# A change to a kernel

A Trainium2 kernel in raw Bass. Each change is traced through the code before it is run; then its result is given, and at the end why.

## The inputs

From the reference program:

~~~python
kernel_name = 'mk_seq_postln_d1_jaxref_r8_39c5bf'
~~~

The reference program's inputs, by name, type and shape:

~~~text
L0_attn_x: float32 [16, 256, 128]
L0_attn_Wg: float32 [128, 128]
L0_attn_bg: float32 [128]
L0_attn_Wv: float32 [128, 128]
L0_attn_bv: float32 [128]
L0_attn_Wo: float32 [128, 128]
L0_attn_bo: float32 [128]
L0_ffn_w_gate: float32 [352, 128]
L0_ffn_w_up: float32 [352, 128]
L0_ffn_w_down: float32 [128, 352]
~~~

## The kernel

This version passes the check below. Parts that the changes do not touch are left out, as marked.

~~~python
from contextlib import ExitStack
import concourse.bass as bass
from concourse import mybir
F32 = mybir.dt.float32
BF16 = mybir.dt.bfloat16
F16 = mybir.dt.float16
I32 = mybir.dt.int32
ALU = mybir.AluOpType
ACT = mybir.ActivationFunctionType
AX = mybir.AxisListType
P = 128
B, T, D = 16, 256, 128
NT = T // P
H = 16
HD = D // H
I = 352
QB = 16
XB = D // QB
HB = I // QB
KC = [(0, 128), (128, 128), (256, 96)]
PAIRS = H // 2
OW = HD + 1
VP = 32
HP = 3 * P
GROUPS = H // 4
GVR, YR, PR = 5, 4, 3
SCW = 384
ROUND = 1.5 * 2.0 ** 22
MASKED = -60000.0
KG = 32
ZS = 256.0
NUDGE = 1.0 + 2.0 ** -22
UNNUDGE = 1.0 - 2.0 ** -22
STEP, STEP_OFF = 2.0 ** 22, -4.0
LN_EPS = 1e-5
N2_LOW, N2_HIGH = 0.25, 1e30
FIRST, LAST = -3, B + 4
BATCH_STEPS = ("x^T psum", "x^T", "gv psum", "g", "v", "g*g", "|g|^2", "|g|")
HEAD_STEPS = ("gene", "norm", "value", "gene^T psum", "gene^T", "norm^T", "dot psum", "norms + 1e-8",
# ... lines 40 to 43 left out
TAIL_STEPS = ("attention^T psum", "attention^T", "projection psum", "x + projection", "y",
# ... lines 45 to 51 left out
BATCH_N, HEAD_N = len(BATCH_STEPS), len(HEAD_STEPS)
ALL_N = BATCH_N + H * HEAD_N + len(TAIL_STEPS)
def before(step, b, hd=None):
    if hd is not None:
        return b * ALL_N + 1 + hd * HEAD_N + (BATCH_N + HEAD_STEPS.index(step))
    if step in BATCH_STEPS:
        return b * ALL_N + 1 + BATCH_STEPS.index(step)
    return b * ALL_N + 1 + (BATCH_N + H * HEAD_N + TAIL_STEPS.index(step))
def need(eng, sem, n):
    if isinstance(n, int) and n <= 0:
        return
    eng.wait_ge(sem, n)
def layer(nc, x, x_turned, wgvT, WoT, bg, bv, bo, w_gate, w_up, w_down, out):
    with ExitStack() as ctx:
        def sb(name, shape, dt=F32):
            return ctx.enter_context(nc.sbuf_tensor(name, shape, dt))
        def ps(name, shape, dt=F32):
            return ctx.enter_context(nc.psum_tensor(name, shape, dt))
        def sem(name):
            return ctx.enter_context(nc.semaphore(name))
        identf = sb("identf", [P, P])
        ident16 = sb("ident16", [P, P], F16)
# ... lines 74 to 91 left out
        WQ = 6 * P + I
# ... lines 93 to 109 left out
        gh = sb("gh", [P, NT * H, HD])
        A16 = sb("A16", [P, NT * H, 4, HD], F16)
        Bf = sb("Bf", [P, NT * H, HD])
        B16 = sb("B16", [P, NT * H, 4, HD], F16)
        gw = sb("gw", [P, NT * H, HD])
        rs = sb("rs", [P, NT * H])
# ... lines 116 to 120 left out
        AT = sb("AT", [P, 2, 4, T], F16)
        BT = sb("BT", [P, 2, 4, T], F16)
# ... lines 123 to 155 left out
        mv2 = sb("mv2", [P, NT, 2])
        ve2 = sb("ve2", [P, NT])
        rstd2 = sb("rstd2", [P, NT])
        nm2 = sb("nm2", [P, NT])
        nb2 = sb("nb2", [P, NT])
        yo = sb("yo", [P, 2, NT, D])
        S = ps("S", [P, 3, 512])
        OT = ps("OT", [P, 512])
        WA = ps("WA", [P, 512])
        WB = ps("WB", [P, 512])
        WC = ps("WC", [P, 512])
        WD = ps("WD", [P, 512])
        WB16 = WB[:, :].bitcast(F16)
        ld_w = sem("ld_w")
        ld_b = sem("ld_b")
        ld_f = sem("ld_f")
        ld_x = [sem("ld_x0"), sem("ld_x1")]
        ld_r = [sem("ld_r0"), sem("ld_r1")]
        st_o = [sem("st_o0"), sem("st_o1")]
        c_pool = sem("c_pool")
        c_dve = sem("c_dve")
        s_setup = sem("s_setup")
        c_pe = sem("c_pe")
        s_gv = sem("s_gv")
        s_gvc = sem("s_gvc")
        s_gsq = sem("s_gsq")
        s_n2 = sem("s_n2")
        s_rn = sem("s_rn")
        s_gh = sem("s_gh")
        s_Ahi = sem("s_Ahi")
        s_Alo = sem("s_Alo")
        s_win = sem("s_win")
        s_fit = sem("s_fit")
        s_sum = sem("s_sum")
        s_Bhi = sem("s_Bhi")
        s_Blo = sem("s_Blo")
        s_A = sem("s_A")
        s_B = sem("s_B")
        s_AT = sem("s_AT")
        s_BT = sem("s_BT")
        s_far = sem("s_far")
        s_sc = sem("s_sc")
        s_exp = sem("s_exp")
        s_pv = sem("s_pv")
        s_ot = sem("s_ot")
        s_ob = sem("s_ob")
        s_on = sem("s_on")
        s_attn = sem("s_attn")
        s_aT = sem("s_aT")
        s_xac = sem("s_xac")
        s_wo = sem("s_wo")
        s_ln1 = sem("s_ln1")
        s_rs1 = sem("s_rs1")
        s_y1 = sem("s_y1")
# ... lines 210 to 276 left out
        def flag_set(eng):
            eng.wait_ge(s_flag, 1)
            return eng.value_load(flag[0:1, 0:1], min_val=0, max_val=1) == 1
        xv = x.rearrange("b (n p) d -> b p n d", p=P)
        ov = out.rearrange("b (n p) d -> b p n d", p=P)
        def settle(eng):
            eng.nop(nofuse=True)
        def live(x):
            return 0 <= x < B
        def b3(ap, q=QB):
            return ap.rearrange("p (b q) -> p b q", q=q)
        def bc(ap, n):
            return ap.rearrange("p (b a) -> p b a", a=1).to_broadcast([P, ap.shape[-1], n])
        def after_last(eng, *uses):
            for x, s_read, n in uses:
                if live(x):
                    eng.wait_ge(s_read, n)
                    return
        def gate_up_at(x, k):
            if k == 1 and x >= B - 3:
                return S[:, 0, 0:I], S[:, 1, 0:I]
            return WC[:, 0:I], WD[:, 0:I]
        def h_done(x):
            return NT * x + (2 if x < B - 3 else 1)
        def copied(t):
            return t if t <= B else t + 1
        def twice(t):
            return t[:, :, :].rearrange("p q (r d) -> p q r d", r=1).to_broadcast([P, NT * H, 2, HD])
# ... lines 305 to 307 left out
        def _(sp):
            sp.dma_start(xT[:, 0, :], x_turned[0]).then_inc(ld_x[0], 16)
            sp.dma_start(wgv[:, :], wgvT).then_inc(ld_w, 16)
            sp.dma_start(bgrow[:, :], bg.rearrange("(a n) -> a n", a=1)).then_inc(ld_w, 16)
            sp.dma_start(borow[:, :], bo.rearrange("(a n) -> a n", a=1)).then_inc(ld_b, 16)
            sp.dma_start(bvcol[:, :], bv.rearrange("(n a) -> n a", a=1)).then_inc(ld_b, 16)
            sp.dma_start(woT[:, :], WoT).then_inc(ld_b, 16)
            sp.dma_start(xT[:, 1, :], x_turned[1]).then_inc(ld_x[1], 16)
            sp.wait_ge(c_pool, 3)
            for n, w in enumerate((w_gate, w_up)):
                v = wf[:, n * 3 * P:(n + 1) * 3 * P].rearrange("p (c k) -> p c k", k=P)
                sp.dma_start(v[:, 0:2, :], w[0:2 * P].rearrange("(c p) k -> p c k", p=P)).then_inc(ld_f, 16)
                sp.dma_start(v[0:I - 2 * P, 2, :], w[2 * P:I]).then_inc(ld_f, 16)
            sp.dma_start(wf[:, 6 * P:WQ], w_down).then_inc(ld_f, 16)
            for t in range(FIRST, LAST + 2):
                if live(t + 3) and t + 3 >= 2:
                    need(sp, s_gv, t + 2)
                    sp.dma_start(xT[:, (t + 3) % 2, :], x_turned[t + 3]).then_inc(ld_x[(t + 3) % 2], 16)
                if live(t):
                    need(sp, s_ln1, 5 * (t - 2) + 1)
                    sp.dma_start(x_res[:, t % 2], xv[t]).then_inc(ld_r[t % 2], 16)
                if live(t - 5):
                    sp.wait_ge(s_yo, NT * (t - 5) + NT)
                    sp.dma_start(ov[t - 5], yo[:, (t - 5) % 2]).then_inc(st_o[(t - 5) % 2], 16)
            for k in range(2):
                sp.wait_ge(st_o[k], 16 * B // 2)
            with sp.If(flag_set(sp)):
                with sp.Fori(0, B) as b:
                    sp.wait_ge(r_step, before("x^T psum", b))
                    settle(sp)
                    sp.dma_start(r_x[:, :, :], xv[b]).then_inc(r_load, 16)
                    sp.wait_ge(r_step, before("out 1", b) + 1)
                    settle(sp)
                    sp.dma_start(ov[b], r_y1[:, :, :]).then_inc(r_store, 16)
                    sp.wait_ge(r_store, 16 * (b + 1))
                    settle(sp)
        @block.gpsimd
        def _(pool):
# ... lines 346 to 355 left out
            def band(m, fill):
                for k, sign in ((0, 1), (1, -1), (2, 1)):
                    blk = m[:, k * P:(k + 1) * P]
                    pool.affine_select(out=blk, in_=blk, compare_op=ALU.is_ge, fill=fill, base=0,
                                       pattern=[[sign, P]], channel_multiplier=-sign).then_inc(c_pool, 1)
            band(win16, 0.0)
            pool.wait_ge(c_pool, 6)
            pool.tensor_copy(ident16[:, :], identf[:, :]).then_inc(c_pool, 1)
            pool.memset(ones16[:, :], 1.0).then_inc(c_pool, 1)
            pool.memset(bias16[:, :], 0.0).then_inc(c_pool, 1)
# ... lines 366 to 375 left out
            def values_rest():
                pool.memset(gv[:, 2:GVR, :, H - 1:2 * H, OW:VP], 0.0).then_inc(c_pool, 1)
# ... lines 378 to 392 left out
            def newton(x):
                y0 = rn[:, :]
                pool.wait_ge(s_n2, 3 * x + 3)
                sd = seed[:, :].bitcast(F32)
                for k in range(3):
                    src = sd if k == 0 else y0
                    if k:
                        pool.wait_ge(s_rn, 12 * x + 4 * k)
                    else:
                        need(pool, s_gh, x)
                    pool.tensor_tensor(nt0[:, :], src, src, ALU.mult).then_inc(s_rn, 1)
                    pool.wait_ge(s_rn, 12 * x + 4 * k + 1)
                    pool.tensor_tensor(nt0[:, :], nt0[:, :], n2[:, x, :], ALU.mult).then_inc(s_rn, 1)
                    pool.wait_ge(s_rn, 12 * x + 4 * k + 2)
                    settle(pool)
                    pool.tensor_scalar(nt0[:, :], nt0[:, :], -0.5, 1.5, ALU.mult, ALU.add).then_inc(s_rn, 1)
                    pool.wait_ge(s_rn, 12 * x + 4 * k + 3)
                    pool.tensor_tensor(y0, nt0[:, :], src, ALU.mult).then_inc(s_rn, 1)
            def h_over_scale(x, k):
                if k == 0:
                    pool.wait_ge(s_hs, 3 * x + 3)
                    need(pool, s_hn, NT * x)
                    pool.tensor_scalar(hrn[:, :, :].rearrange("p n b -> p (n b)"), hr[:, :], -UNNUDGE, 1.0,
                                       ALU.mult, ALU.mult).then_inc(s_hrn, 1)
                pool.wait_ge(s_hrn, x + 1)
                need(pool, s_hr, 2 * (NT * (x - 1) + k) + 2)
                pool.tensor_tensor(b3(hn[:, k]), b3(h[:, k]), bc(hrn[:, k], QB), ALU.mult).then_inc(s_hn, 1)
            def h_times_scale(x, k):
                pool.wait_ge(s_hr, 2 * (NT * x + k) + 2)
                need(pool, s_hqT, NT * (x - 1) + k + 1)
                pool.tensor_tensor(b3(hq[:, k, 0:I]), b3(hm[:, k]), bc(hs[:, k], QB), ALU.mult).then_inc(s_hq, 1)
            def rstd(x, mv, ve, r, nm, nb, s_in, n_in, s_out):
                pool.wait_ge(s_in, n_in)
                settle(pool)
                pool.tensor_scalar(ve[:, :], mv[:, :, 1], 1.0, LN_EPS, ALU.mult, ALU.add).then_inc(s_out, 1)
                pool.tensor_scalar(nm[:, :], mv[:, :, 0], -1.0, 1.0, ALU.mult, ALU.mult).then_inc(s_out, 1)
                pool.wait_ge(s_out, 4 * x + 1)
                pool.tensor_tensor(r[:, :], ve[:, :], mhalf[:, 0:NT], ALU.pow).then_inc(s_out, 1)
                pool.wait_ge(s_out, 4 * x + 3)
                pool.tensor_tensor(nb[:, :], nm[:, :], r[:, :], ALU.mult).then_inc(s_out, 1)
            for t in range(FIRST, LAST + 1):
                if live(t + 2):
                    newton(t + 2)
                if live(t + 1):
                    pool.wait_ge(s_fit, 8 * (t + 1) + 8)
                    need(pool, s_B, t + 1)
                    pool.tensor_copy(B16[:, :, 0:3:2, :], twice(Bf)).then_inc(s_Bhi, 1)
                if live(t - 2) and t != B + 1:
                    rstd(t - 2, mv1, ve1, rstd1, nm1, nb1, s_ln1, 5 * (t - 2) + 5, s_rs1)
                if live(t + 2):
                    pool.wait_ge(s_gh, t + 3)
                    need(pool, s_A, t + 2)
                    pool.tensor_copy(A16[:, :, 0:2, :], twice(gh)).then_inc(s_Ahi, 1)
                if t == -2:
                    values_rest()
                if t == -1:
                    bias_rows()
                if live(t - 3):
                    h_over_scale(t - 3, 0)
                    h_over_scale(t - 3, 1)
                    h_times_scale(t - 3, 0)
                if t == B:
                    rstd(B - 1, mv1, ve1, rstd1, nm1, nb1, s_ln1, 5 * B, s_rs1)
                if live(t - 4):
                    rstd(t - 4, mv2, ve2, rstd2, nm2, nb2, s_ln2, 5 * (t - 4) + 5, s_rs2)
# ... lines 458 to 474 left out
        def _(act):
            def exps(x, p):
                if not live(x):
                    return
                group = GROUPS * x + p // 2
                need(act, s_pv, group - PR + 1)
                for k in range(2):
                    hd = 2 * p + k
                    act.wait_ge(s_sc, H * x + hd + 1)
                    act.activation(Pm[:, group % PR, hd % 4, :], S[:, (H * x + hd) % 3, 0:SCW],
                                   ACT.Exp, scale=1.0 / ZS).then_inc(s_exp, 1)
            def ln_apply(yy, r, nb, dst, s_done):
                for k in range(NT):
                    act.activation(dst[:, k, :], yy[:, k, :], ACT.Identity, bias=nb[:, k:k + 1],
                                   scale=r[:, k:k + 1]).then_inc(s_done, 1)
            def values_out(x, half):
                act.wait_ge(s_pv, GROUPS * x + 2 * half + 2)
                need(act, s_ob, x)
                act.activation(OTs[:, half, :], OT[:, 0:T], ACT.Copy).then_inc(s_ot, 1)
            def step_of_h(x, k):
                if x == 0 and k == 0:
                    act.wait_ge(s_off, 1)
                act.wait_ge(s_hn, NT * x + k + 1)
                act.activation(hu[:, k], hn[:, k], ACT.Abs, bias=off[:, :], scale=STEP).then_inc(s_hu, 1)
            def apply_1(t):
                act.wait_ge(s_rs1, 4 * (t - 2) + 4)
                need(act, s_ln2, 5 * (t - 2 - YR) + 1)
                need(act, s_xq, 9 * (t - 2 - YR) + 4)
                ln_apply(y, rstd1, nb1, y1[:, (t - 2) % YR], s_y1)
            def tanh(x, k):
                act.wait_ge(s_gu, NT * x + k + 1)
                need(act, s_hh, NT * x + k - 1)
                act.activation(th[:, k, :], gate_up_at(x, k)[0], ACT.Tanh, scale=0.5).then_inc(s_th, 1)
            for t in range(FIRST, LAST + 1):
                if t > 0:
                    exps(t, 0)
                if t == B + 1:
                    apply_1(t)
                if live(t - 3):
                    tanh(t - 3, 1)
                if t > 0:
                    exps(t, 1)
                if live(t - 1):
                    values_out(t - 1, 1)
                if live(t + 1):
                    act.wait_ge(s_A, t + 2)
                    need(act, s_sc, H * t)
                    act.activation(AT[:, (t + 1) % 2].rearrange("p c t -> p (c t)"), WB16, ACT.Copy).then_inc(s_AT, 1)
                exps(t, 2)
                if live(t - 2) and t != B + 1:
                    apply_1(t)
                exps(t, 3)
                if live(t - 4):
                    for k, bank in enumerate((WC, WD if t <= B else S[:, 2])):
                        act.wait_ge(s_hqT, NT * (t - 4) + k + 1)
                        need(act, s_dn, t - 4)
                        act.activation(hqT[:, k, :], bank[:, 0:HP], ACT.Copy).then_inc(s_hqTc, 1)
                exps(t, 4)
                if live(t - 3):
                    step_of_h(t - 3, 0)
                if live(t + 1):
                    act.wait_ge(s_B, t + 2)
                    act.activation(BT[:, (t + 1) % 2].rearrange("p c t -> p (c t)"), WB16, ACT.Copy).then_inc(s_BT, 1)
                if live(t - 3):
                    step_of_h(t - 3, 1)
                exps(t, 5)
                if t == B:
                    act.wait_ge(s_aT, t)
                    need(act, s_wo, t - 1)
                    act.activation(xaT[:, 0:T], WC[:, 0:T], ACT.Copy).then_inc(s_xac, 1)
                    act.wait_ge(s_xqT, t - 1)
                    need(act, s_gu, NT * (t - 2))
                    act.activation(xaT[:, T:2 * T], WC[:, T:2 * T], ACT.Copy).then_inc(s_xac, 1)
                elif live(t - 1) or live(t - 2):
                    c0, c1 = 0 if live(t - 1) else T, 2 * T if live(t - 2) else T
# ... lines 550 to 554 left out
                    need(act, s_gu, NT * (min(t - 3, B - 1) + 1))
                    act.activation(xaT[:, c0:c1], WC[:, c0:c1], ACT.Copy).then_inc(s_xac, 1)
                if t == -1:
                    act.wait_ge(s_far, 3 * (P // KG - 1))
                    exps(0, 0)
                if live(t + 3):
# ... lines 561 to 568 left out
                    act.activation(gv[:, x % GVR, :, :, 0:HD].rearrange("p n h d -> p (n h) d"),
                                   WA[:, :].rearrange("p (q d) -> p q d", d=HD), ACT.Copy).then_inc(s_gvc, 1)
                if live(t):
                    values_out(t, 0)
# ... lines 573 to 595 left out
        def _(pe):
            def biases():
                pe.wait_ge(ld_b, 16 * 3)
                pe.wait_ge(c_dve, 1)
                pe.matmul(WC[:, 0:D], onesf[0:1, :], bgrow[:, :], start=True, stop=True)
                pe.matmul(WC[:, D:2 * D], bvrep[:, :], woT[:, :], start=True, stop=False)
                pe.matmul(WC[:, D:2 * D], onesf[0:1, :], borow[:, :], start=False, stop=True).then_inc(c_pe, 1)
            def turn_gate_up_weights():
                pe.wait_ge(c_dve, 11)
                for n, bank in ((0, WC), (1, WD)):
                    for c, (k0, kn) in enumerate(KC):
                        src = wf[0:kn, (3 * n + c) * P:(3 * n + c + 1) * P]
                        i = pe.transpose(bank[:, k0:k0 + kn], src, identf[0:kn, 0:kn])
                i.then_inc(c_pe, 1)
            def turn_down_weights():
                pe.wait_ge(c_dve, 13)
                for c, (k0, kn) in enumerate(KC):
                    i = pe.transpose(WD[0:kn, c * P:(c + 1) * P], wf[:, 6 * P + k0:6 * P + k0 + kn], identf[:, :])
                i.then_inc(c_pe, 1)
            pe.wait_ge(c_pool, 1)
            pe.wait_ge(ld_w, 16 * 2)
            def scores(x, p):
                if not live(x):
                    return
                if p == 0:
                    pe.wait_ge(s_AT, x + 1)
                    pe.wait_ge(s_BT, x + 1)
                need(pe, s_exp, H * x + 2 * p - 1)
                pair = [(2 * p + k, (H * x + 2 * p + k) % 3) for k in range(2)]
                for kt in range(NT):
                    for hd, bank in pair:
                        r, c = 32 * (hd % 4), hd // 4
                        for k0 in range(0, P, KG):
                            at, n = (k0, P + KG) if kt == 0 else (T + k0, P - k0)
                            q = kt * P + k0
                            pe.matmul(S[k0:k0 + KG, bank, at:at + n], AT[r:r + 32, x % 2, c, q:q + KG],
                                      BT[r:r + 32, x % 2, c, q:q + n], start=(kt == 0), stop=False)
                near = mask16[:, :].rearrange("p (b c) -> p b c", c=P)
                for n, (hd, bank) in enumerate(pair):
                    m = 32 * (hd % 4)
                    for k0 in range(0, P, KG):
                        i = pe.matmul(S[k0:k0 + KG, bank, 0:SCW].rearrange("p (b c) -> p b c", c=P)[:, :, k0:k0 + KG],
                                      ident16[m:m + KG, m:m + KG], near[m:m + KG, :, m:m + KG],
                                      start=False, stop=True)
                    i.then_inc(s_sc, 1)
            def values(x, c):
                if not live(x):
                    return
                if c == 0:
                    pe.wait_ge(s_gvc, x + 1)
                    if x == 0:
                        pe.wait_ge(c_pool, 23)
                pe.wait_ge(s_exp, H * x + 4 * c + 4)
                if c % 2 == 0:
                    need(pe, s_ot, 2 * x + c // 2)
                for kt, (q0, q1) in enumerate(((0, T), (T, SCW))):
                    for g in range(4):
                        at = VP * (2 * H * (NT * (x % GVR) + kt) + H + 4 * c + g) - OW * (c % 2)
                        i = pe.matmul(OT[VP * g:VP * (g + 1), T - (q1 - q0):T], gv_flat[:, at:at + VP],
                                      Pm[:, (GROUPS * x + c) % PR, g, q0:q1],
                                      start=(kt == 0 and c % 2 == 0), stop=(kt == 1 and c % 2 == 1))
                i.then_inc(s_pv, 1)
            def values_back(x):
                after_last(pe, (x + 2, s_fit, 8 * (x + 2) + 5))
                after_last(pe, (x + 3, s_gvc, x + 4))
                need(pe, s_attn, x)
                pe.wait_ge(s_ot, 2 * x + 2)
                for n in range(NT):
                    for half in range(2):
                        o = (n * H + 8 * half) * OW
                        i = pe.matmul(WA[:, o:o + 8 * OW], OTs[:, half, n * P:(n + 1) * P],
                                      pick[:, :, :, :].rearrange("p c g e -> p (c g e)"), start=True, stop=True)
                i.then_inc(s_ob, 1)
            def project(t):
                after_last(pe, (t + 2, s_fit, 8 * (t + 2) + 1), (t + 1, s_BT, t + 2),
                           (t - 2, s_ln1, 5 * (t - 2) + 1))
                pe.wait_ge(s_xac, t)
                for k in range(NT):
                    pe.matmul(WB[:, k * D:(k + 1) * D], xaT[:, k * P:(k + 1) * P], woT[:, :],
                              start=(k == 0), stop=False)
                pe.matmul(WB[:, 0:T].rearrange("p (n d) -> p n d", n=NT), ones16[:, :],
                          bias16[:, D:2 * D].rearrange("p (a d) -> p a d", a=1).to_broadcast([P, NT, D]),
                          start=False, stop=True).then_inc(s_wo, 1)
            def gate_up(x, k, g, u):
                lhs = xaT[:, T + k * P:T + (k + 1) * P]
                pe.matmul(g, lhs, wguT[:, 0:I], start=True, stop=True)
                pe.matmul(u, lhs, wguT[:, I:2 * I], start=True, stop=True).then_inc(s_gu, 1)
            def turn16(src, s_done):
                for c in range(4):
                    for n in range(NT):
                        i = pe.transpose(WB16[:, c * T + n * P:c * T + (n + 1) * P], src[:, n * H + 4 * c:n * H + 4 * c + 4].rearrange("p h r d -> p (h r d)"),
                                         ident16[:, :])
                i.then_inc(s_done, 1)
            for t in range(FIRST, LAST + 1):
                if t > 0:
                    scores(t, 0)
                if live(t - 3):
                    if t < B:
                        pe.wait_ge(s_h, NT * (t - 3) + 1)
                    else:
                        pe.wait_ge(s_exp, H * B)
                        if t > B:
                            pe.wait_ge(s_h, NT * (t - 4) + 2)
                    gate_up(t - 3, 1, *gate_up_at(t - 3, 1))
                if t == 2:
                    turn_gate_up_weights()
                if t > 0:
                    scores(t, 1)
                values(t - 1, 3)
                if live(t + 1):
                    after_last(pe, (t - 2, s_ln1, 5 * (t - 2) + 1), (t + 1, s_fit, 8 * (t + 1) + 1))
                    pe.wait_ge(s_Alo, t + 2)
                    if t == -1:
                        pe.wait_ge(c_pool, 9)
                    turn16(A16, s_A)
                scores(t, 2)
                if live(t - 4):
                    after_last(pe, (t - 3, s_h, h_done(t - 3)))
                    for k, bank in enumerate((WC, WD if t <= B else S[:, 2])):
                        pe.wait_ge(s_hq, NT * (t - 4) + k + 1)
                        for n in range(3):
                            i = pe.transpose(bank[:, n * P:(n + 1) * P], hq[:, k, n * P:(n + 1) * P], identf[:, :])
                        i.then_inc(s_hqT, 1)
                scores(t, 3)
                if live(t + 1):
                    pe.wait_ge(s_AT, t + 2)
                    pe.wait_ge(s_Blo, t + 2)
                    turn16(B16, s_B)
                if live(t - 1):
                    values_back(t - 1)
                values(t, 0)
                if t == 2:
                    turn_down_weights()
                scores(t, 4)
                if live(t - 4):
                    for k in range(NT):
                        pe.wait_ge(s_hqTc, NT * (t - 4) + (k + 1 if t > B else NT))
                        for n, (k0, kn) in enumerate(KC):
                            i = pe.matmul(WD[:, k * D:(k + 1) * D], hqT[0:kn, k, n * P:(n + 1) * P], wdT[0:kn, n, :],
                                          start=(n == 0), stop=(n == 2))
# ... lines 736 to 742 left out
                if live(t - 1):
                    after_last(pe, *wc_last)
                    pe.wait_ge(s_attn, t)
                    for k in range(NT):
# ... lines 747 to 751 left out
                if live(t - 2):
                    after_last(pe, *wc_last)
                    pe.wait_ge(s_xq, 9 * (t - 2) + 9)
                    for k in range(NT):
                        i = pe.transpose(WC[:, T + k * P:T + (k + 1) * P], xm[:, k * D:(k + 1) * D], identf[:, :])
                    i.then_inc(s_xqT, 1)
                if live(t + 3):
                    after_last(pe, (t - 1, s_attn, t), (t + 1, s_fit, 8 * (t + 1) + 5), (t + 2, s_gvc, t + 3))
                    pe.wait_ge(ld_x[(t + 3) % 2], 16 * ((t + 3) // 2 + 1))
                    for k in range(NT):
# ... lines 762 to 764 left out
                    if t < 0:
                        pe.matmul(genes, onesf[0:1, :], bgrow[:, :].rearrange("p (a d) -> p a d", a=1)
                                  .to_broadcast([1, NT, D]), start=False, stop=True).then_inc(s_gv, 1)
                    else:
                        if t == 0:
                            pe.wait_ge(c_pool, 30)
                        pe.matmul(genes, ones16[:, :],
                                  bias16[:, 0:D].rearrange("p (a d) -> p a d", a=1).to_broadcast([P, NT, D]),
                                  start=False, stop=True).then_inc(s_gv, 1)
                    if t == -3:
                        biases()
                if live(t + 2):
                    after_last(pe, (t + 1, s_BT, t + 2), (t - 2, s_ln1, 5 * (t - 2) + 1))
                    pe.wait_ge(s_Alo, t + 3)
                    if t == -2:
                        pe.wait_ge(c_pool, 9)
                    for qt, blks in ((0, ((0, 0),)), (1, ((1, 0), (2, 1)))):
                        todo = [(blk, kt, r) for blk, kt in blks for r in (0, 2)]
                        for n, (blk, kt, r) in enumerate(todo):
                            i = pe.matmul(WB[:, qt * D:(qt + 1) * D], win16[:, blk * P:(blk + 1) * P],
                                          A16[:, kt * H:(kt + 1) * H, r, :], start=(n == 0), stop=(n == len(todo) - 1))
                    i.then_inc(s_win, 1)
                values(t, 1)
                scores(t, 6)
                if live(t - 2):
                    if t == 2:
                        pe.wait_ge(c_dve, 15)
                    pe.wait_ge(s_xac, copied(t) + (t == B))
                    after_last(pe, (t - 4, s_ln2, 5 * (t - 4) + 1), (t - 3, s_h, h_done(t - 3)))
                    gate_up(t - 2, 0, *gate_up_at(t - 2, 0))
                scores(t, 7)
                if t == -1:
                    scores(0, 1)
                if live(t + 2):
                    after_last(pe, (t + 3, s_gvc, t + 4), (t - 1, s_attn, t))
                    pe.wait_ge(s_fit, 8 * (t + 2) + 4)
                    pe.matmul(WA[:, 0:NT * H], onesf[:, :], rden[:, :], start=True, stop=True).then_inc(s_sum, 1)
                if live(t - 1) and t < B:
                    project(t)
                values(t, 2)
            pe.wait_ge(s_okmin, 3)
            pe.matmul(WC[:, 0:1], onesf[:, :], ok[:, 0:1], start=True, stop=True).then_inc(s_oksum, 1)
            def turn_back(dst, src, rows=P):
                for n in range(NT):
                    i = pe.transpose(dst[0:rows, n * P:(n + 1) * P], src(n), identf[:, :])
                return i
            with pe.If(flag_set(pe)):
                with pe.Fori(0, B) as b:
# ... lines 813 to 819 left out
                    for n in range(NT):
                        i = pe.matmul(WB[:, 2 * D * n:2 * D * (n + 1)], r_xT[:, n * P:(n + 1) * P], wgv[:, :],
                                      start=True, stop=True)
                    i.then_inc(r_step, 1)
                    with pe.Fori(0, H) as hd:
                        pe.wait_ge(r_step, before("gene^T psum", b, hd))
                        settle(pe)
                        turn_back(WA, lambda n: r_gene[:, n, :], HD)
                        turn_back(WB, lambda n: r_norm[:, n:n + 1], 1).then_inc(r_step, 1)
                        pe.wait_ge(r_step, before("dot psum", b, hd))
                        settle(pe)
                        for bank, vec, rows in ((WC, r_geneT, HD), (WA, r_normT, 1)):
                            pe.matmul(bank[:, 0:P], vec[0:rows, 0:P], vec[0:rows, 0:P], start=True, stop=True)
                            i = pe.matmul(bank[:, P:SCW], vec[0:rows, P:T], vec[0:rows, :],
                                          start=True, stop=True)
# ... lines 835 to 849 left out
                        pe.matmul(WC[:, HD:2 * HD], r_pT[:, 2 * P:SCW], r_value[:, 1, :],
                                  start=False, stop=True).then_inc(r_step, 1)
                    pe.wait_ge(r_step, before("attention^T psum", b))
                    settle(pe)
# ... lines 854 to 863 left out
                    for k in range(NT):
# ... lines 865 to 867 left out
                        pe.matmul(WB[:, 0:I], r_xT[:, k * P:(k + 1) * P], wguT[:, I:2 * I],
                                  start=True, stop=True).then_inc(r_step, 1)
                    pe.wait_ge(r_step, before("hq^T psum", b))
                    settle(pe)
# ... lines 872 to 884 left out
        def _(dve):
# ... lines 886 to 892 left out
            def weights_to_scale():
                dve.wait_ge(ld_f, 16 * 5)
                dve.tensor_reduce(wq_max[:, :], b3(wf[:, :]), AX.X, ALU.max, apply_absolute_value=True)\
                    .then_inc(c_dve, 1)
                dve.wait_ge(c_dve, 3)
                dve.tensor_scalar(wq_s[:, :], wq_max[:, :], 1.0 / 6.0, 1e-12, ALU.mult, ALU.max).then_inc(c_dve, 1)
                dve.wait_ge(c_dve, 4)
                dve.tensor_scalar(wq_max[:, :], wq_s[:, :], NUDGE, None, ALU.mult).then_inc(c_dve, 1)
                dve.wait_ge(c_dve, 5)
                dve.reciprocal(wq_r[:, :], wq_max[:, :]).then_inc(c_dve, 1)
                dve.wait_ge(c_dve, 6)
                dve.tensor_tensor(b3(wf[:, :]), b3(wf[:, :]), bc(wq_r[:, :], QB), ALU.mult).then_inc(c_dve, 1)
            def weights_exponent():
                dve.wait_ge(c_dve, 7)
                dve.tensor_scalar(wq_u[:, :].bitcast(I32), wf[:, :].bitcast(I32), 0x7F800000, None,
                                  ALU.bitwise_and).then_inc(c_dve, 1)
                dve.wait_ge(c_dve, 8)
                dve.tensor_scalar(wq_u[:, :], wq_u[:, :], 1.0, ROUND, ALU.max, ALU.mult).then_inc(c_dve, 1)
            def weights_round():
                dve.wait_ge(c_dve, 9)
                dve.tensor_tensor(wq_m[:, :], wf[:, :], wq_u[:, :], ALU.add).then_inc(c_dve, 1)
            def weights_grid():
                dve.wait_ge(c_dve, 10)
                dve.tensor_tensor(wq_m[:, :], wq_m[:, :], wq_u[:, :], ALU.subtract).then_inc(s_setup, 1)
            def weights_scaled():
                dve.wait_ge(s_setup, 1)
                dve.tensor_tensor(b3(wf[:, :]), b3(wq_m[:, :]), bc(wq_s[:, :], QB), ALU.mult).then_inc(c_dve, 1)
            def gate_up_weights():
                dve.wait_ge(c_pe, 2)
                dve.tensor_copy(wguT[:, 0:I], WC[:, 0:I]).then_inc(c_dve, 1)
                dve.tensor_copy(wguT[:, I:2 * I], WD[:, 0:I]).then_inc(c_dve, 1)
            def down_weights():
                dve.wait_ge(c_pe, 3)
                dve.tensor_scalar(wdT[:, 0:2, :].rearrange("p c n -> p (c n)"), WD[:, 0:2 * P], 0.5, None,
                                  ALU.mult).then_inc(c_dve, 1)
                dve.tensor_scalar(wdT[0:I - 2 * P, 2, :], WD[0:I - 2 * P, 2 * P:3 * P], 0.5, None,
                                  ALU.mult).then_inc(c_dve, 1)
            def gene_size(x, step):
                need(dve, s_n2, 3 * x + step)
                if step == 0:
                    dve.wait_ge(s_gsq, x + 1)
                    dve.tensor_reduce(n2[:, x, :], gsq[:, :, :], AX.X, ALU.add).then_inc(s_n2, 1)
                elif step == 1:
                    need(dve, s_rn, 12 * x)
                    dve.tensor_scalar(seed[:, :], n2[:, x, :].bitcast(I32), 1, None,
                                      ALU.logical_shift_right).then_inc(s_n2, 1)
                else:
                    dve.tensor_scalar(seed[:, :], seed[:, :], -1.0, float(0x5F3759DF), ALU.mult,
                                      ALU.add).then_inc(s_n2, 1)
            def sizes_in_range():
                every = n2[:, :, :].rearrange("p b h -> p (b h)")
                dve.wait_ge(s_n2, 3 * B)
                dve.tensor_scalar(ok[:, :], every, N2_LOW, None, ALU.is_ge).then_inc(s_okmin, 1)
                dve.wait_ge(s_okmin, 1)
                dve.scalar_tensor_tensor(out=ok[:, :], in0=every, scalar=N2_HIGH, in1=ok[:, :],
                                         op0=ALU.is_le, op1=ALU.mult).then_inc(s_okmin, 1)
                dve.wait_ge(s_okmin, 2)
                dve.tensor_reduce(ok[:, 0:1], ok[:, :], AX.X, ALU.min).then_inc(s_okmin, 1)
            def ln_sums(x, s, yy, st):
                dve.wait_ge(s, 5 * x + 1)
                for k in range(NT):
                    dve.bn_stats(st[:, k, :], yy[:, k, :]).then_inc(s, 1)
            def ln_aggr(x, s, st, mv):
                dve.wait_ge(s, 5 * x + 3)
                settle(dve)
                for k in range(NT):
                    dve.bn_aggr(mv[:, k, :], st[:, k, :]).then_inc(s, 1)
            def residual_1(x):
                dve.wait_ge(s_wo, x + 1)
                dve.wait_ge(ld_r[x % 2], 16 * (x // 2 + 1))
                need(dve, s_y1, NT * x)
                dve.tensor_tensor(y[:, :, :], x_res[:, x % 2],
                                  WB[:, 0:T].rearrange("p (n d) -> p n d", n=NT), ALU.add).then_inc(s_ln1, 1)
            def residual_2(t):
                dve.wait_ge(s_dn, t - 3)
                need(dve, s_yo, NT * (t - 4))
                dve.tensor_tensor(y2[:, :, :], y1[:, (t - 4) % YR],
                                  WD[:, 0:T].rearrange("p (n d) -> p n d", n=NT), ALU.add).then_inc(s_ln2, 1)
            def low_B(x):
                dve.wait_ge(s_Bhi, x + 1)
                need(dve, s_B, x)
                dve.tensor_tensor(B16[:, :, 1:4:2, :], twice(Bf), B16[:, :, 0:3:2, :], ALU.subtract).then_inc(s_Blo, 1)
            def gate(x, k):
                dve.wait_ge(s_th, NT * x + k + 1)
                need(dve, s_h, NT * x + k)
                dve.scalar_tensor_tensor(out=hh[:, :], in0=th[:, k, :], scalar=1.0, in1=gate_up_at(x, k)[0],
                                         op0=ALU.add, op1=ALU.mult).then_inc(s_hh, 1)
            def up(x, k):
                dve.wait_ge(s_hh, NT * x + k + 1)
                need(dve, s_hn, NT * (x - 1) + k + 1)
                dve.tensor_tensor(h[:, k, :], hh[:, :], gate_up_at(x, k)[1], ALU.mult).then_inc(s_h, 1)
            def round_h(x, k, step):
                if step == 0:
                    dve.wait_ge(s_hu, NT * x + k + 1)
                    need(dve, s_hq, NT * (x - 1) + k + 1)
                    op = ALU.add
                else:
                    dve.wait_ge(s_hr, 2 * (NT * x + k) + 1)
                    op = ALU.subtract
                dve.scalar_tensor_tensor(out=hm[:, k], in0=hu[:, k], scalar=ROUND, in1=hm[:, k] if step else hn[:, k],
                                         op0=ALU.max, op1=op).then_inc(s_hr, 1)
            def h_scale(x, step):
                need(dve, s_hs, 3 * x + step)
                if step == 0:
                    dve.wait_ge(s_h, NT * x + NT)
                    dve.tensor_reduce(hmax[:, :], b3(h[:, :, :].rearrange("p n i -> p (n i)")), AX.X, ALU.max,
                                      apply_absolute_value=True).then_inc(s_hs, 1)
                elif step == 1:
                    need(dve, s_hq, NT * x)
# ... lines 1002 to 1006 left out
            def quant_x(x, step):
# ... lines 1008 to 1010 left out
                if step == 0:
                    dve.wait_ge(s_y1, NT * x + NT)
                    i = dve.tensor_reduce(xmax[:, :], b3(y1f), AX.X, ALU.max, apply_absolute_value=True)
                elif step == 1:
                    i = dve.tensor_scalar(xs[:, :], xmax[:, :], 1.0 / 6.0, 1e-12, ALU.mult, ALU.max)
# ... lines 1016 to 1033 left out
            for t in range(FIRST, LAST + 1):
                if live(t - 2) and t != B + 1:
                    residual_1(t - 2)
                if live(t + 1):
                    n = 8 * (t + 1)
                    dve.wait_ge(s_sum, t + 2)
                    dve.tensor_reduce(tot[:, :], WA[:, 0:NT * H].rearrange("p (n h) -> p h n", n=NT), AX.X, ALU.add)\
                        .then_inc(s_fit, 1)
                if live(t - 2) and t != B + 1:
                    ln_sums(t - 2, s_ln1, y, st1)
                if live(t + 1):
                    dve.wait_ge(s_fit, n + 5)
                    dve.reciprocal(rtot[:, :], tot[:, :]).then_inc(s_fit, 1)
                if live(t - 2) and t != B + 1:
                    ln_aggr(t - 2, s_ln1, st1, mv1)
                if live(t + 1):
                    dve.wait_ge(s_fit, n + 6)
                    dve.tensor_tensor(fit[:, :].rearrange("p (n h) -> p n h", n=NT),
                                      rden[:, :].rearrange("p (n h) -> p n h", n=NT),
                                      rtot[:, :].rearrange("p (a h) -> p a h", a=1)
                                      .to_broadcast([P, NT, H]), ALU.mult).then_inc(s_fit, 1)
                if live(t + 1):
                    dve.wait_ge(s_fit, n + 7)
                    need(dve, s_Blo, t + 1)
                    dve.scalar_tensor_tensor(out=Bf[:, :, :], in0=gh[:, :, :], scalar=ZS / 2, in1=bc(fit[:, :], HD),
                                             op0=ALU.mult, op1=ALU.mult).then_inc(s_fit, 1)
                if t == 2:
                    gate_up_weights()
# ... lines 1062 to 1072 left out
                if live(t + 2):
                    dve.wait_ge(s_rn, 12 * (t + 2) + 12)
                    dve.wait_ge(s_gvc, t + 3)
                    need(dve, s_Alo, t + 2)
                    need(dve, s_fit, 8 * (t + 2))
                    dve.tensor_tensor(gh[:, :, :],
                                      gv[:, (t + 2) % GVR, :, 0:H, 0:HD].rearrange("p n h d -> p n h d"),
# ... lines 1080 to 1103 left out
                if t == B:
                    for step in range(5):
                        quant_x(t - 2, step)
                if live(t - 2) and t <= B:
                    quant_x(t - 2, 5)
                    quant_x(t - 2, 6)
                    quant_x(t - 2, 7)
                    quant_x(t - 2, 8)
                if t == 2:
                    down_weights()
                if live(t + 2):
                    dve.wait_ge(s_Ahi, t + 3)
                    need(dve, s_A, t + 2)
                    dve.tensor_tensor(A16[:, :, 2:4, :], twice(gh), A16[:, :, 0:2, :], ALU.subtract).then_inc(s_Alo, 1)
                if live(t - 3):
                    round_h(t - 3, 0, 0)
                if live(t - 4) and t != B + 1:
                    residual_2(t)
                if live(t - 3):
                    round_h(t - 3, 0, 1)
                if live(t - 4) and t != B + 1:
                    ln_sums(t - 4, s_ln2, y2, st2)
                if t == B:
                    residual_1(B - 1)
                    ln_sums(B - 1, s_ln1, y, st1)
                    ln_aggr(B - 1, s_ln1, st1, mv1)
                if live(t - 3):
                    round_h(t - 3, 1, 0)
# ... lines 1132 to 1138 left out
                if live(t + 2):
                    n = 8 * (t + 2)
                    dve.wait_ge(s_win, t + 3)
                    dve.tensor_tensor(gw[:, :, :].rearrange("p h d -> p (h d)"), gh[:, :, :].rearrange("p h d -> p (h d)"),
                                      WB[:, 0:T], ALU.mult).then_inc(s_fit, 1)
                if early_genes:
                    gene_size(t + 3, 1)
                if live(t + 2):
                    dve.wait_ge(s_fit, n + 1)
                    dve.tensor_reduce(rs[:, :], gw[:, :, :], AX.X, ALU.add).then_inc(s_fit, 1)
                if early_genes:
                    gene_size(t + 3, 2)
                if live(t + 2):
                    dve.wait_ge(s_fit, n + 2)
                    dve.tensor_scalar(den[:, :], rs[:, :], 0.5 / T, 1.0, ALU.mult, ALU.add).then_inc(s_fit, 1)
                    dve.wait_ge(s_fit, n + 3)
                    dve.reciprocal(rden[:, :], den[:, :]).then_inc(s_fit, 1)
                if live(t - 2):
                    gate(t - 2, 0)
# ... lines 1158 to 1174 left out
            dve.tensor_scalar(flag[:, :], WC[0:1, 0:1], P - 0.5, None, ALU.is_lt).then_inc(s_flag, 1)
            def quantise(b, name, src, n):
                nb = n // QB
                small = 1e-12 if name == "x" else 2e-12
# ... lines 1179 to 1181 left out
                settle(dve)
                dve.tensor_reduce(mx, b3(src), AX.X, ALU.max, apply_absolute_value=True).then_inc(r_step, 1)
                dve.wait_ge(r_step, before(name + " scale", b))
                settle(dve)
# ... lines 1186 to 1193 left out
                settle(dve)
                dve.tensor_tensor(b3(val), b3(src), bc(rec, QB), ALU.mult).then_inc(r_step, 1)
                dve.wait_ge(r_step, before(name + " exponent", b))
                settle(dve)
# ... lines 1198 to 1210 left out
                dve.tensor_tensor(b3(val), b3(val), bc(sc, QB), ALU.mult).then_inc(r_step, 1)
            def layer_norm(b, n, dst):
                for k in range(NT):
                    dve.wait_ge(r_step, before("stats%s %d" % (n, k), b))
# ... lines 1215 to 1225 left out
            def general_head(b, hd):
# ... lines 1227 to 1240 left out
                settle(dve)
                dve.tensor_copy(r_normT[:, :], WB[0:1, 0:T]).then_inc(r_step, 1)
                dve.wait_ge(r_step, before("norms + 1e-8", b, hd))
                settle(dve)
# ... lines 1245 to 1305 left out
            with dve.If(flag_set(dve)):
# ... lines 1307 to 1310 left out
                with dve.Fori(0, B) as b:
# ... lines 1312 to 1337 left out
                    dve.tensor_tensor(r_y[:, :, :], r_x[:, :, :],
                                      WB[:, 0:T].rearrange("p (n d) -> p n d", n=NT), ALU.add).then_inc(r_step, 1)
                    dve.wait_ge(r_step, before("y", b))
                    settle(dve)
# ... lines 1342 to 1349 left out
                    for k in range(NT):
# ... lines 1351 to 1355 left out
                        settle(dve)
                        dve.tensor_tensor(r_h[:, k, :], r_hh[:, :], WB[:, 0:I], ALU.mult).then_inc(r_step, 1)
                    quantise(b, "h", r_h[:, :, :].rearrange("p n i -> p (n i)"), NT * I)
                    for k, bank in enumerate((WA, WB)):
# ... lines 1360 to 1369 left out
def kernel(**inputs):
# ... lines 1371 to 1384 left out
    for name, a in laid.items():
        a = np.ascontiguousarray(a)
        arrays[name + "_dram"] = a
        args.append(nc.dram_tensor(name + "_dram", a.shape, mybir.dt.from_np(a.dtype), kind="ExternalInput").ap())
    out = nc.dram_tensor("out_dram", (B, T, D), F32, kind="ExternalOutput").ap()
# ... lines 1390 to 1392 left out
~~~

## The check

Each version is built for the chip and then run in the instruction-level simulator with its race detector on. The run must end, and the outputs must be finite and agree with the reference within bounds. A version can fail by a data race, a semaphore race, a deadlock, NaN or inf, wrong values, a read of memory that it has not written, or a refusal by the build. The simulator fills memory that was never written with NaN and refuses most reads of bytes that still belong to an earlier tile. The race detector takes semaphore waits and drains, with what follows from them, as order. Queue order serves between TensorE's matmuls and transposes, except in the row-tile case below; on another engine it does not order a compute instruction's write after an earlier compute instruction's read, whatever the distance. It also counts as data races, when nothing orders them, two engines on one PSUM bank and 32-partition quadrant, reads included; two matmuls from different row tiles of one tiling mode into one bank and quadrant; and two Pool instructions in which different Q7 cores both read or both write the same 16 partitions, the cores being counted from each operand's start partition. A wait on an engine's compute instruction covers its earlier compute instructions. Most reads of SBUF or PSUM bytes last written under another tensor's name are refused, padding included.

## Change 1, to the kernel above

~~~diff
--- before.py
+++ after.py
@@ -319,6 +319,11 @@
                 sp.dma_start(v[:, 0:2, :], w[0:2 * P].rearrange("(c p) k -> p c k", p=P)).then_inc(ld_f, 16)
                 sp.dma_start(v[0:I - 2 * P, 2, :], w[2 * P:I]).then_inc(ld_f, 16)
             sp.dma_start(wf[:, 6 * P:WQ], w_down).then_inc(ld_f, 16)
+            def turned(src, dst, x, s_done):
+                for n in range(NT):
+                    sp.dma_start(dst[:, x % 2, :, n * P:(n + 1) * P],
+                                 src[:, n * H:(n + 1) * H].rearrange("p h r d -> p (h r d)"),
+                                 transpose=True).then_inc(s_done, 16)
             for t in range(FIRST, LAST + 2):
                 if live(t + 3) and t + 3 >= 2:
                     need(sp, s_gv, t + 2)
@@ -329,6 +334,14 @@
                 if live(t - 5):
                     sp.wait_ge(s_yo, NT * (t - 5) + NT)
                     sp.dma_start(ov[t - 5], yo[:, (t - 5) % 2]).then_inc(st_o[(t - 5) % 2], 16)
+                if live(t + 1):
+                    need(sp, s_sc, H * t)
+                    sp.wait_ge(s_Blo, t + 2)
+                    turned(B16, BT, t + 1, s_B)
+                if live(t + 2):
+                    need(sp, s_sc, H * (t + 1))
+                    sp.wait_ge(s_Alo, t + 3)
+                    turned(A16, AT, t + 2, s_A)
             for k in range(2):
                 sp.wait_ge(st_o[k], 16 * B // 2)
             with sp.If(flag_set(sp)):
~~~

### Trace

1. The diff, in order.
   - Hunk 1 adds the helper `turned(src, dst, x, s_done)` to the SP block. It makes two DMAs with `transpose=True`, each from 512 fp16 columns of `src` to `dst[:, x % 2, :, n*128:(n+1)*128]`, and each adds 16 to `s_done`.
   - Hunk 2a, for `live(t + 1)`: wait on `s_sc` (`H * t`) and `s_Blo` (`t + 2`), then `turned(B16, BT, t + 1, s_B)`.
   - Hunk 2b, for `live(t + 2)`: wait on `s_sc` (`H * (t + 1)`) and `s_Alo` (`t + 3`), then `turned(A16, AT, t + 2, s_A)`.
   - Nothing in the PE, Activation, Pool or Vector blocks changes.

2. Operand legality of the helper. `A16` is `[128, 32, 4, 8]` fp16. The slice `n*16:(n+1)*16` gives `[128, 16, 4, 8]`, flattened to `[128, 512]`, contiguous. `AT` is `[128, 2, 4, 256]` fp16, so the destination is `[128, 4, 128]`, 65536 elements on both sides. The engine is SP, the dtype 2 bytes, the destination SBUF, the partitions 128, and the start offsets (multiples of 256 bytes within each tensor) keep 32-byte alignment if the tensor base has it. The Trainium skill's page "DMA: Bandwidth & Descriptors" limits the transpose to hardware descriptor generation, 2-byte dtypes, a partition dimension that is a multiple of 16, and an SBUF destination; all are met. Whether the builder takes a 2-D source with a 3-D destination is not settled by the printed lines. Column `c*128 + j` going to partition `j`, block `c` would be the layout that `turn16` makes.

3. Dependencies at the first SP trips. At t = -3, `live(-2)` and `live(-1)` are false, so nothing is added. At t = -2, `live(0)` holds for hunk 2b: `need(sp, s_sc, -16)` returns at once, `s_Alo >= 1` is waited for, and the A transposes for x = 0 go out, adding 32 to `s_A`. At t = -1, `s_Blo >= 1` is waited for and the B transposes for x = 0 go out, adding 32 to `s_B`; then, after `s_Alo >= 2` (`s_sc` count 0 is skipped), the A transposes for x = 1 go out.

4. Can SP hang here? `s_Alo` reaches 1 from the Vector `A16[:, :, 2:4, :]` instruction at t = -2, which waits on `s_Ahi` and not on SP. At t = 5, SP wants `s_sc >= 16*6 = 96` for its A transpose of x = 7, so heads of x = 5 must be scored. PE issues those in its t = 5 trip. The next DMAs that SP issues after this in its queue are `xT` for x = 9 and `x_res` for t = 6; the `xT` load is used by PE in its t = 6 trip, which follows those scores. No cycle shows. At the last trips, t = 14 wants `s_sc >= 240` for x = 16, but `live(16)` is false, so that block is skipped; t = 14 for B of x = 15 wants 224, which comes. Extra increments can only satisfy waits early.

5. Who else increments `s_A`? The PE block still has `turn16(A16, s_A)` under `live(t + 1)`, ending in `i.then_inc(s_done, 1)`. For t = -1 this adds 1 after `pe.wait_ge(s_Alo, 1)`. So after `s_Alo` = 1, two producers are free to run: the PE transposes into `WB16`, adding 1, and the two DMAs, adding 32 in steps. No SP line waits for PE's transpose, and no PE line before `turn16` waits for SP's.

6. Question: does some waiter count on the old meaning? Activation has `act.wait_ge(s_A, t + 2)` at t = -1, that is `s_A >= 1`, followed by the copy of `WB16` to `AT[:, 0]`. The value 1 can now come from PE's last transpose or from any engine's share of the first DMA. The page named in step 2 also says an intermediate value of a DMA's semaphore does not tell which bytes have landed, and that SP may write 16 − k immediately. So the wait at 1 can be met by increments that say nothing of `WB16`. Nothing orders the two, so this is a wait that different increments can meet. It stands on the first batch.

7. The same with Pool and Vector. Pool waits `need(pool, s_A, t + 2)` before overwriting `A16`: at t = -1 that is `s_A >= 1`. Vector waits the same before its half. With `s_A` at 16 or 32 from the DMA, Pool can overwrite while PE still reads; with `s_A` at 1 from PE, Pool can overwrite while the DMA still reads. From the second batch on, `s_A` is at least 33 against a wanted 2, so the guards mean nothing.

8. `s_B` likewise. PE's `turn16(B16, s_B)` adds 1 at t = -1; SP adds 32 after the same `s_Blo >= 1`. Readers are `act.wait_ge(s_B, t + 2)`, `need(pool, s_B, t + 1)` and `need(dve, s_B, x)`. Activation's can be met by either producer.

9. The destination. Activation still writes `AT[:, (t + 1) % 2]` and `BT[:, (t + 1) % 2]` and increments `s_AT` and `s_BT`. For x = 0 the DMA writes `AT[:, 0]` after `s_Alo`, and the Activation copy writes the same bytes after `s_A >= 1`. Full completion of both DMAs needs 32, or 33 with PE's own; nothing waits for that. For `AT` and `BT`, `scores` waits only on `s_AT` and `s_BT`, so its read of `AT` is also unordered with the DMA's write. This is a data race on 4 blocks × 256 columns.

10. Which comes first in time? The Activation wait on `s_A` at x = 0 stands before its write of `AT[:, 0]`. The PE increment and the DMA increments are already unordered at that wait. Pool's `s_A >= 1` at t = -1 also precedes its overwrite of `A16`. So the ambiguous wait precedes each of the racing accesses, on every schedule.

11. Values. Both paths are meant to give the same numbers in `AT`, so a clean run without detection might even look right in early trips, but Activation reading `WB` before PE finished would mix data. This ranks below the races.

12. Weighing. The faults are the mixed use of `s_A` and `s_B` (certain, met at the first batch), the double writing of `AT` and `BT` beside unguarded reads of `A16` and `B16` (also certain, met just after), and possible refusal of the transposing DMA's shapes at build, which no printed line decides. The forecast is a semaphore race on `s_A`, with a data race as the nearest alternative.

Verdict before the run: it fails with a semaphore race (chance of passing: 2 in 100).

### Result

The version failed with a semaphore race.

~~~text
SemaphoreRace: Activation (I-1465) waits for semaphore $126 s_A >= 1, which can be met by SP (I-66) (incremented it to 16) and also by SP (I-67) (incremented it to 32): on hardware the wait may pass after either.
~~~

## Trying a fix

Steps 5 and 6 found it: Activation's `s_A >= 1` is met by SP I-66 (16) or I-67 (32). Steps 7 to 9 give its companions. The repair makes SP the only turner, has consumers count whole batches, and keeps PE's `WB` and `A16` ordering.

~~~diff
--- before.py
+++ after.py
@@ -321,8 +321,9 @@
             sp.dma_start(wf[:, 6 * P:WQ], w_down).then_inc(ld_f, 16)
             def turned(src, dst, x, s_done):
-                for n in range(NT):
-                    sp.dma_start(dst[:, x % 2, :, n * P:(n + 1) * P],
-                                 src[:, n * H:(n + 1) * H].rearrange("p h r d -> p (h r d)"),
-                                 transpose=True).then_inc(s_done, 16)
+                for c in range(4):
+                    for n in range(NT):
+                        sp.dma_start(dst[:, x % 2, c, n * P:(n + 1) * P],
+                                     src[:, n * H + 4 * c:n * H + 4 * c + 4].rearrange("p h r d -> p (h r d)"),
+                                     transpose=True).then_inc(s_done, 16)
             for t in range(FIRST, LAST + 2):
                 if live(t + 3) and t + 3 >= 2:
@@ -449,5 +450,5 @@
                 if live(t + 1):
                     pool.wait_ge(s_fit, 8 * (t + 1) + 8)
-                    need(pool, s_B, t + 1)
+                    need(pool, s_B, 128 * (t + 1))
                     pool.tensor_copy(B16[:, :, 0:3:2, :], twice(Bf)).then_inc(s_Bhi, 1)
                 if live(t - 2) and t != B + 1:
@@ -455,5 +456,5 @@
                 if live(t + 2):
                     pool.wait_ge(s_gh, t + 3)
-                    need(pool, s_A, t + 2)
+                    need(pool, s_A, 128 * (t + 2))
                     pool.tensor_copy(A16[:, :, 0:2, :], twice(gh)).then_inc(s_Ahi, 1)
                 if t == -2:
@@ -531,7 +532,6 @@
                     values_out(t - 1, 1)
                 if live(t + 1):
-                    act.wait_ge(s_A, t + 2)
+                    act.wait_ge(s_Alo, t + 2)
                     need(act, s_sc, H * t)
-                    act.activation(AT[:, (t + 1) % 2].rearrange("p c t -> p (c t)"), WB16, ACT.Copy).then_inc(s_AT, 1)
                 exps(t, 2)
                 if live(t - 2) and t != B + 1:
@@ -547,6 +547,5 @@
                     step_of_h(t - 3, 0)
                 if live(t + 1):
-                    act.wait_ge(s_B, t + 2)
-                    act.activation(BT[:, (t + 1) % 2].rearrange("p c t -> p (c t)"), WB16, ACT.Copy).then_inc(s_BT, 1)
+                    act.wait_ge(s_Blo, t + 2)
                 if live(t - 3):
                     step_of_h(t - 3, 1)
@@ -632,6 +631,6 @@
                     return
                 if p == 0:
-                    pe.wait_ge(s_AT, x + 1)
-                    pe.wait_ge(s_BT, x + 1)
+                    pe.wait_ge(s_A, 128 * (x + 1))
+                    pe.wait_ge(s_B, 128 * (x + 1))
                 need(pe, s_exp, H * x + 2 * p - 1)
                 pair = [(2 * p + k, (H * x + 2 * p + k) % 3) for k in range(2)]
@@ -681,6 +680,5 @@
                 i.then_inc(s_ob, 1)
             def project(t):
-                after_last(pe, (t + 2, s_fit, 8 * (t + 2) + 1), (t + 1, s_BT, t + 2),
-                           (t - 2, s_ln1, 5 * (t - 2) + 1))
+                after_last(pe, (t + 2, s_fit, 8 * (t + 2) + 1), (t - 2, s_ln1, 5 * (t - 2) + 1))
                 pe.wait_ge(s_xac, t)
                 for k in range(NT):
@@ -721,5 +719,4 @@
                     if t == -1:
                         pe.wait_ge(c_pool, 9)
-                    turn16(A16, s_A)
                 scores(t, 2)
                 if live(t - 4):
@@ -732,7 +729,5 @@
                 scores(t, 3)
                 if live(t + 1):
-                    pe.wait_ge(s_AT, t + 2)
                     pe.wait_ge(s_Blo, t + 2)
-                    turn16(B16, s_B)
                 if live(t - 1):
                     values_back(t - 1)
@@ -788,5 +783,5 @@
                         biases()
                 if live(t + 2):
-                    after_last(pe, (t + 1, s_BT, t + 2), (t - 2, s_ln1, 5 * (t - 2) + 1))
+                    after_last(pe, (t - 2, s_ln1, 5 * (t - 2) + 1), (t + 1, s_fit, 8 * (t + 1) + 1))
                     pe.wait_ge(s_Alo, t + 3)
                     if t == -2:
@@ -984,5 +979,5 @@
             def low_B(x):
                 dve.wait_ge(s_Bhi, x + 1)
-                need(dve, s_B, x)
+                need(dve, s_B, 128 * x)
                 dve.tensor_tensor(B16[:, :, 1:4:2, :], twice(Bf), B16[:, :, 0:3:2, :], ALU.subtract).then_inc(s_Blo, 1)
             def gate(x, k):
@@ -1127,5 +1122,5 @@
                 if live(t + 2):
                     dve.wait_ge(s_Ahi, t + 3)
-                    need(dve, s_A, t + 2)
+                    need(dve, s_A, 128 * (t + 2))
                     dve.tensor_tensor(A16[:, :, 2:4, :], twice(gh), A16[:, :, 0:2, :], ALU.subtract).then_inc(s_Alo, 1)
                 if live(t - 3):
~~~

Each batch adds 8 DMAs of 16, so 128, to `s_A` and `s_B`. The next batch's DMAs follow the low half's write, which waits for that total, so no partial count is used. Square 128 by 128 turns settle the layout. `WB` keeps its `s_ln1` or `s_fit` guards. The new risks are left-out lines that use the four semaphores or lean on the removed copies; these keep the forecast moderate. Chance of passing: 70 in 100.

The patched version passed the check.

The run confirms, in the simulator and not on a chip, that whole-batch counts with PE's turns and Activation's copies gone cure the fault. No run tested one hunk alone. The waits on `s_Alo` and `s_Blo` in Activation and PE may be more order than needed. "Steps 5 and 6 found it" is too wide: step 6 set PE against the first DMA. `turn16` stays, uncalled.

## Why change 1 failed

The deciding rule is the message's: different increments must not be able to meet one wait. An increment that the wait does not count, and that could help to meet it in place of one that it counts, must come after the wait, or after those that it counts. SP issues the two DMAs of a batch with no wait between them, so their increments are unordered, and a wait for 1 does not count both. Before the change PE alone added 1 per batch, and its next increment stood behind `s_Alo`, whose write waited for the last one.

A chip would be harmed too (not run). The Trainium skill, "DMA: Bandwidth & Descriptors", says an intermediate semaphore value does not tell which bytes have landed. Activation could copy `WB` before PE finishes writing it, and "PSUM — Partial Sum Buffer" makes that overlap a bank collision with wrong data. Pool could also overwrite `A16` early.

The trace in hindsight. The forecast was right, and by the real cause. Step 6 decided it, helped by step 5, though the message names the two SP DMAs of the batch, a pair that step 6 did not name: it set PE against the first DMA, under the same rule.

Two claims are false. Step 7: "From the second batch on, `s_A` is at least 33 against a wanted 2". The guard is useless either way. Step 10: "the ambiguous wait precedes each of the racing accesses, on every schedule". The first DMAs' read of `A16` and write of `AT[:, 0]` stand behind `s_Alo` alone; the accesses of Activation, Pool and Vector that race with them come after a wait on `s_A`.

The patched version lacks step 9's double writing of `AT` and `BT`, since the Activation copies are gone. Step 2's doubt is settled in part: the failing version was built with the 3-D destination, and the patched version turns square 128 by 128 blocks.

To carry over. When a DMA takes over a result that a compute instruction produced, recount every wait on its semaphore at 16 per DMA, and either remove the old producer and its copies or count and order what they still add to that semaphore and write to that buffer.
